# A change to a kernel

A Trainium2 kernel in raw Bass. Each change is traced through the code before it is run; then its result is given, and at the end why.

## The inputs

From the reference program:

~~~python
kernel_name = 'mk_gnn_resnorm_d2_gnn_r8_5ea9e6'
~~~

The reference program's inputs, by name, type and shape:

~~~text
x: float32 [12500, 64]
src: int32 [400000]
dst: int32 [400000]
L0_gnn_W: float32 [64, 128]
L0_gnn_b: float32 [64]
L0_gnn_gamma: float32 [64]
L0_gnn_beta: float32 [64]
L1_gnn_Ws1: float32 [64, 64]
L1_gnn_Wd1: float32 [64, 64]
L1_gnn_as1: float32 [2, 32]
L1_gnn_ad1: float32 [2, 32]
L1_gnn_b1: float32 [64]
L1_gnn_Ws2: float32 [64, 64]
L1_gnn_Wd2: float32 [64, 64]
L1_gnn_as2: float32 [2, 32]
L1_gnn_ad2: float32 [2, 32]
L1_gnn_b2: float32 [64]
L1_gnn_Ws3: float32 [64, 64]
L1_gnn_Wd3: float32 [64, 64]
L1_gnn_as3: float32 [2, 32]
L1_gnn_ad3: float32 [2, 32]
L1_gnn_b3: float32 [64]
~~~

## The kernel

This version passes the check below. Parts that the changes do not touch are left out, as marked.

~~~python
from contextlib import ExitStack
import numpy as np
import concourse.bass as bass
from concourse import mybir
P = 128
N, E, C, H, CH = 12500, 400000, 64, 2, 32
EPP = E // P
J = 25
SLOTS = 5
ITER = EPP // (J * SLOTS)
JI = J * SLOTS
CHUNKS = EPP // J
NPP = 98
NPAD = NPP * P
LASTN = N - (P - 1) * NPP
GN = 7
GROUPS = NPP // GN
PAIRS = GROUPS // 2
ROW = C + 4
SW = H * (CH + 1)
# ... lines 21 to 26 stand in the diff
BN_EPS, LN_EPS = 1e-5, 1e-5
# ... lines 28 to 34 stand in the diff
        def sb(name, shape, dt=f32):
            return ctx.enter_context(nc.sbuf_tensor(name, shape, dt))
        def ps(name, shape):
            return ctx.enter_context(nc.psum_tensor(name, shape, f32))
        def sem(name):
            return ctx.enter_context(nc.semaphore(name))
        def dram(name, shape, dt=f32):
            return nc.dram_tensor(name, shape, dt, kind="Internal").ap()
        table = dram("table", (NPAD, ROW))
        dst_term = dram("dst_term", (NPAD, C))
        sums = dram("sums", (E, ROW))
# ... lines 46 to 56 stand in the diff
        F = sb("F", [P, SW * J1])
        S = sb("S", [P, SW * J1])
        stage_rows = sb("stage_rows", [P, J, ROW])
        ein = sb("ein", [P, C * J])
        z = sb("z", [P, C * J])
        z2 = sb("z2", [P, C * J])
        run_max = sb("run_max", [P, H, J1])
        logit0 = sb("logit0", [P, H, J])
        logit = sb("logit", [P, H, J])
        exps = sb("exps", [P, 2, H, J])
# ... lines 67 to 72 stand in the diff
        mean = sb("mean", [P, GN])
        var = sb("var", [P, GN])
        hT = sb("hT", [C, GN * P])
        tstage = sb("tstage", [P, 2, GN * ROW])
        astage = sb("astage", [P, 2, GN * C])
        end_ids = sb("end_ids", [P, NPP + 2 * GN], i32)
        start_ids = sb("start_ids", [P, NPP], i32)
        end_ring = sb("end_ring", [P, 2, GN], i32)
        start_ring = sb("start_ring", [P, 2, GN], i32)
        has = sb("has", [P, NPP])
        first_ids = sb("first_ids", [P, 1], i32)
        patch_ids = sb("patch_ids", [P, 1], i32)
        first_rows = sb("first_rows", [P, ROW])
# ... lines 86 to 92 stand in the diff
        adb = sb("adb", [C, LAYERS, C])
        wcat = sb("wcat", [C, LAYERS, ROW])
        wl = sb("wl", [C, ROW])
        biasb = sb("biasb", [P, LAYERS, C])
        b0b = sb("b0b", [P, C])
        gammab = sb("gammab", [P, C])
# ... lines 99 to 101 left out
        bn = sb("bn", [P, 2, C])
        bn_s = sb("bn_s", [P, C])
        bn_t = sb("bn_t", [P, C])
        prev_i = sb("prev_i", [P, 1], i32)
# ... lines 106 to 123 stand in the diff
        sum_row = sb("sum_row", [SW, P + 1])
        tail_row = sb("tail_row", [SW, 2, P])
        patch = sb("patch", [P, ROW])
        pmax = sb("pmax", [P, 3, SW])
# ... lines 128 to 140 stand in the diff
        stage2 = rows[:, 3 * CW:3 * CW + J * ROW].rearrange("p (j r) -> p j r", r=ROW)
        in2 = rows[:, 3 * CW + J * ROW:3 * CW + J * ROW + C * J]
        conv_in, conv_u = (ein[:, :], in2), (z[:, :], z2[:, :])
        conv_x, conv_f, conv_s = (X[:, :], X2), (F[:, :], F2), (S[:, :], S2)
        conv_st = (stage_rows[:, :, :], stage2)
        X4 = X[:, :].rearrange("p (h c j) -> p h c j", h=H, j=J1)
        F4 = F[:, :].rearrange("p (h c j) -> p h c j", h=H, j=J1)
        S3 = S[:, :].rearrange("p (c j) -> p c j", j=J1)
        X3 = X[:, :].rearrange("p (c j) -> p c j", j=J1)
        F3 = F[:, :].rearrange("p (c j) -> p c j", j=J1)
        z3 = z[:, :].rearrange("p (c j) -> p c j", j=J)
        z23 = z2[:, :].rearrange("p (c j) -> p c j", j=J)
        ein_jc = ein[:, :].rearrange("p (j c) -> p j c", c=C)
        node4 = [node_rows[:, k, :].rearrange("p (n r) -> p n r", r=ROW) for k in range(2)]
# ... lines 155 to 171 stand in the diff
        conv_gathered = [sem(f"conv_gathered{k}") for k in range(SLOTS)]
        gat_gathered = [sem(f"gat_gathered{k}") for k in range(SLOTS)]
        ein_loaded, msgs_stored = sem("ein_loaded"), sem("msgs_stored")
# ... lines 175 to 179 left out
        nodes_fetched = [sem(f"nodes_fetched{k}") for k in range(2)]
        patch_gathered, patch_scattered = sem("patch_gathered"), sem("patch_scattered")
        out_stored = sem("out_stored")
# ... lines 183 to 191 stand in the diff
        h_ready, h_T, hT_ready, projected, staged = (
            sem(n) for n in ("h_ready", "h_T", "hT_ready", "projected", "staged"))
        stage_free = [sem(f"stage_free{k}") for k in range(2)]
# ... lines 195 to 209 left out
        x_p = x[0:(P - 1) * NPP, :].rearrange("(p i) c -> p i c", i=NPP)
        out_p = out[0:(P - 1) * NPP, :].rearrange("(p i) c -> p i c", i=NPP)
        PARTS = ((0, 112), (112, P - 1))
        table_p = table.rearrange("(p i) r -> p i r", i=NPP)
        dterm_p = dst_term.rearrange("(p i) r -> p i r", i=NPP)
        sums_p = sums.rearrange("(p j) r -> p j r", j=EPP)
# ... lines 216 to 222 stand in the diff
            def held(s, v):
                sp.wait_ge(s, v)
                sp.sem_inc(sp_turn, 1)
            sp.dma_start(dst_i, dst_p).then_inc(in_dst, 16)
# ... lines 227 to 234 stand in the diff
            sp.dma_start(w0[:, :], W0).then_inc(in_w0, 16)
            for t, v in ((b0b, b0), (gammab, gamma), (betab, beta)):
                sp.dma_start(t[:, :], v.partition_broadcast(P)).then_inc(in_w0, 16)
            sp.dma_start(src_ids[:, 0:EPP], src.rearrange("(p j) -> p j", j=EPP)).then_inc(in_src, 16)
            sp.dma_start(src_ids[:, EPP:EPP + JI], src.rearrange("(p j) -> p j", j=EPP)[:, 0:JI]).then_inc(in_src, 16)
# ... lines 240 to 250 left out
            def write_table(stage, h0):
                with sp.Fori(0, PAIRS) as it:
                    for k in range(2):
                        held(staged, 2 * (h0 + it) + k + 2)
                        sp.dma_start(table_p[:, bass.ds((2 * it + k) * GN, GN), :], tst[k]).then_inc(table_written[k], 16)
                        if stage == 0:
                            sp.dma_start(dterm_p[:, bass.ds((2 * it + k) * GN, GN), :], ast[k]).then_inc(table_written[k], 16)
                    for k in range(2):
                        done = h0 + it + 1
                        held(table_written[k], 32 * (it + 1) if stage == 0 else 16 * (done + PAIRS))
                        if stage > 0:
                            held(starts_scattered[k], 16 * GN * (done - PAIRS))
                        sp.sem_inc(stage_free[k], 1)
            write_table(0, 0)
            def load_terms(it, k):
                sp.dma_start(ast[k], dterm_p[:, bass.ds((2 * it + k) * GN, GN), :]).then_inc(terms_loaded[k], 16)
            for k in range(2):
                load_terms(0, k)
            with sp.Fori(1, PAIRS) as it:
                for k in range(2):
                    held(terms_scattered[k], 16 * GN * it)
# ... lines 272 to 277 left out
            with sp.Fori(0, CHUNKS) as c:
                held(ein_free, c + 1)
                sp.dma_start(ein[:, :], convd_p[:, bass.ds(c * (J * C), J * C)]).then_inc(ein_loaded, 16)
                held(z_ready, c + 1)
                sp.dma_start(msgs[bass.ds(c, 1), :, :].rearrange("a p n -> (a p) n"), z[:, :]).then_inc(msgs_stored, 16)
                held(msgs_stored, 16 * (c + 1))
                sp.sem_inc(z_free, 1)
            def load_msgs(c, k):
                sp.dma_start(conv_in[k], msgs[bass.ds(c, 1), :, :].rearrange("a p n -> (a p) n")).then_inc(msgs_loaded[k], 16)
            def store_sums(K, row0, k):
                held(rows_staged, K + 3)
                sp.dma_start(sums_p[:, bass.ds(row0, J), :], conv_st[k]).then_inc(sums_stored[k], 16)
            def sums_are_stored(k, uses):
# ... lines 291 to 300 stand in the diff
            conv_step(0, 0, True)
            with sp.Fori(0, CHUNKS // 2 - 1) as it:
                conv_step(2 * it + 1, 1, True)
# ... lines 304 to 311 left out
            def gat_layer(L):
                write_table(1, (L + 1) * PAIRS)
                held(firsts_gathered, 16 * (L + 2))
                with nc.allow_non_contiguous_dma(reason="two values per partition"):
                    sp.dma_start(gatd_p[:, 0:1, :].rearrange("p a r -> p (a r)"), first_rows[:, C + 2:ROW]).then_inc(firsts_written, 16)
                held(firsts_written, 16 * (L + 2))
                with sp.Fori(0, ITER) as it:
                    held(alpha_free, L * ITER + it + 1)
                    sp.dma_start(alpha_raw[:, :, :], gatd_p[:, bass.ds(it * JI, JI), :]).then_inc(alpha_loaded, 16)
                    for b in range(SLOTS):
                        K = (L + 1) * CHUNKS + it * SLOTS + b
                        store_sums(K, it * JI + b * J, 0)
# ... lines 324 to 326 left out
            half = NPP // 2
            for n, (a, b) in enumerate(((0, half), (half, NPP))):
                sp.wait_ge(out_ready, (n + 1) * GROUPS // 2)
                for lo, hi in PARTS:
                    sp.dma_start(out_p[lo:hi, a:b, :], feats[lo:hi, a:b, :]).then_inc(out_stored, 16)
                e = min(b, LASTN)
                sp.dma_start(out[(P - 1) * NPP + a:(P - 1) * NPP + e, :].rearrange("(a i) c -> a i c", a=1),
                             feats[P - 1:P, a:e, :]).then_inc(out_stored, 16)
            sp.wait_ge(out_stored, 96)
        @block.gpsimd
        def _(pool):
            def at(col):
                return bass.IndirectOffsetOnAxis(ap=col, axis=0)
            def gather(out_, table_, col):
                return pool.indirect_dma_start(out=out_, out_offset=None, in_=table_, in_offset=at(col))
            def scatter(table_, col, in_):
# ... lines 343 to 371 stand in the diff
                for n in range(GN):
                    scatter(target, start_ring[:, k, n:n + 1], values[:, n, :]).then_inc(scattered[k], 16)
            def table_done(uses):
                for k in range(2):
                    pool.wait_ge(stage_free[k], uses + 1)
                pool.sem_inc(pool_turn, 1)
            def gather_firsts(source, width):
                gather(first_rows[:, 0:width], source, first_ids[:, 0:1]).then_inc(firsts_gathered, 16)
            def edge_turn(gathered, K0, it, fills=()):
                for b in range(SLOTS):
                    pool.wait_ge(slot_ready, K0 + it * SLOTS + b + 1)
                    pool.sem_inc(pool_turn, 1)
                    for j in range(J):
                        gather(slot_rows[:, b, j, :], table, ring_ids[:, b * J + j:b * J + j + 1])\
                            .then_inc(gathered[b], 16)
                    for n in fills[b::SLOTS]:
                        zero_fill(n)
            def complete_first_rows(t):
                pool.wait_ge(sums_free, (t + 1) * CHUNKS + 2)
                pool.sem_inc(pool_turn, 1)
                gather(patch[:, :], sums, patch_ids[:, 0:1]).then_inc(patch_gathered, 16)
                pool.wait_ge(patch_ready, t + 1)
                pool.sem_inc(pool_turn, 1)
                scatter(sums, patch_ids[:, 0:1], patch[:, :]).then_inc(patch_scattered, 16)
                pool.wait_ge(patch_scattered, 16 * (t + 1))
                pool.sem_inc(pool_turn, 1)
            def fetch_nodes(t, it, k):
                pool.wait_ge(node_ids, t * (GROUPS + 2) + 2 * it + k + 1)
                pool.sem_inc(pool_turn, 1)
                for n in range(GN):
                    gather(node4[k][:, n, :], sums, end_ring[:, k, n:n + 1]).then_inc(nodes_fetched[k], 16)
# ... lines 403 to 409 stand in the diff
                    pool.wait_ge(terms_loaded[k], 16 * (it + 1))
                    pool.sem_inc(pool_turn, 1)
                    pool.wait_ge(starts_ready, 2 * it + k + 1)
                    pool.sem_inc(pool_turn, 1)
                    scatter_starts(k, conv_dst, ast[k], terms_scattered)
            with pool.Fori(1, ITER) as it:
                edge_turn(conv_gathered, 0, it)
            def shift(c, k, n):
                pool.wait_ge(msgs_loaded[k], 16 * (n + 1))
                pool.sem_inc(pool_turn, 1)
                pool.wait_ge(conv_u_free, c + 1)
                pool.tensor_tensor(conv_u[k].rearrange("p (c j) -> p c j", j=J),
                                   conv_in[k].rearrange("p (c j) -> p c j", j=J),
                                   bn_t[:, :, None].to_broadcast([P, C, J]), ALU.add).then_inc(shifted, 1)
# ... lines 424 to 428 left out
            with pool.Fori(0, LAYERS) as L:
                complete_first_rows(L)
                def scatter_alphas(it, k):
                    pool.wait_ge(staged, (L + 1) * GROUPS + 2 * it + k + 2)
                    pool.sem_inc(pool_turn, 1)
                    scatter_starts(k, gat_dst, tst[k][:, :, C + 2:ROW], starts_scattered)
# ... lines 435 to 443 left out
                gather_firsts(table, ROW)
                with pool.Fori(0, ITER) as it:
                    edge_turn(gat_gathered, (L + 1) * CHUNKS, it)
# ... lines 447 to 451 left out
        def _(act):
            def held(s, v):
                act.wait_ge(s, v)
                act.sem_inc(act_turn, 1)
            act.sem_inc(staged, 1)
            act.sem_inc(ein_free, 1)
            act.sem_inc(rows_staged, 2)
            act.wait_ge(in_x, 48)
            def project(stage, h0):
# ... lines 461 to 482 stand in the diff
            def tails(t):
                act.wait_ge(tail_in, 2 * t + 1)
# ... lines 485 to 490 stand in the diff
                nc.scalar.copy(start_ring[:, k, :], start_ids[:, k * GN:(k + 1) * GN]).then_inc(starts_ready, 1)
            with act.Fori(1, PAIRS) as it:
                for k in range(2):
                    held(terms_scattered[k], 16 * GN * it)
                    nc.scalar.copy(start_ring[:, k, :], start_ids[:, bass.ds((2 * it + k) * GN, GN)]).then_inc(starts_ready, 1)
            with act.Fori(0, CHUNKS) as c:
                act.wait_ge(ein_loaded, 16 * (c + 1))
                act.sem_inc(act_turn, 1)
                held(X_free, c + 1)
                nc.scalar.copy(F3[:, 0:C, 1:J1], keep[:, None, bass.ds(c * J, J)].to_broadcast([P, C, J]))
                nc.scalar.copy(X3[:, 0:C, 1:J1], ein_jc.rearrange("p j c -> p c j")).then_inc(X_ready, 1)
# ... lines 502 to 504 left out
            def decay(c, k):
                held(conv_sum, c + 1)
                nc.scalar.copy(conv_f[k].rearrange("p (c j) -> p c j", j=J1)[:, :, 1:J1],
                               keep[:, None, bass.ds(c * J, J)].to_broadcast([P, SW, J])).then_inc(conv_F, 1)
            def stage_sums(c, k):
# ... lines 510 to 512 left out
                nc.scalar.copy(conv_st[k][:, :, 0:SW],
# ... lines 514 to 521 left out
            def gat_pass(L):
                with act.Fori(0, ITER) as it:
                    for b in range(SLOTS):
                        K = L * CHUNKS + it * SLOTS + b
                        act.wait_ge(exps_in, K + 1)
                        for h in range(H):
                            nc.scalar.activation(F4[:, h, :, 1:J1],
                                                 exps[:, 0, h, None, :].to_broadcast([P, CH + 1, J]), ACT.Exp)
# ... lines 530 to 533 left out
                        nc.scalar.copy(stage_rows[:, :, SW:ROW], run_max[:, :, 1:J1].rearrange("p h j -> p j h"))
                        nc.scalar.copy(stage_rows[:, :, 0:SW], S3[:, :, 1:J1].rearrange("p c j -> p j c")).then_inc(rows_staged, 1)
# ... lines 536 to 546 left out
        def _(pe):
            pe.wait_ge(in_w0, 64)
            pe.wait_ge(consts_ready, 1)
# ... lines 550 to 566 stand in the diff
                        last.then_inc(h_T, 1)
                        pe.wait_ge(staged, q + 1)
                        pe.sem_inc(pe_turn, 1)
                        pe.wait_ge(hT_ready, q + 1)
# ... lines 571 to 578 stand in the diff
                pe.sem_inc(pe_turn, 1)
                for k in range(2):
                    last = nc.tensor.transpose(pR[0:SW, k * P:(k + 1) * P], ends[:, k, :], ident[:, :])
                last.then_inc(ends_T, 1)
                pe.wait_ge(carry_ready, t + 1)
                pe.sem_inc(pe_turn, 1)
                nc.tensor.transpose(pB[:, 0:SW], sum_row[:, 0:P], ident[0:SW, 0:SW])
                nc.tensor.transpose(pB[:, P:P + SW], max_row[:, 0:P], ident[0:SW, 0:SW]).then_inc(carry_T, 1)
            project(0, 0)
            pe.wait_ge(stat_ready, 1)
            nc.tensor.matmul(pS[:, 0:2 * C], ones[:, :], stat[:, :, :].rearrange("p a c -> p (a c)"),
# ... lines 590 to 595 left out
        def _(dve):
            v = nc.vector
            def bc(ap, shape):
                return ap.to_broadcast(shape)
# ... lines 600 to 621 stand in the diff
            dve.drain()
            v.tensor_tensor(flags[:, 3:4], flags[:, 0:1], flags[:, 1:2], ALU.mult)
            v.tensor_scalar(reset[:, :], keep[:, :], BIG, BIG, ALU.mult, ALU.subtract)
            v.tensor_copy(flags[:, 5:6], edge0[:, :])
            dve.drain()
            v.scalar_tensor_tensor(flags[:, 4:5], flags[:, 2:3], -1.0, flags[:, 5:6], ALU.add, ALU.add)
            v.tensor_scalar(flags[:, 3:4], flags[:, 3:4], BIG, BIG, ALU.mult, ALU.subtract)
# ... lines 629 to 699 stand in the diff
            v.tensor_scalar(tmp_none[:, :], query[:, 1:NPP + 1], float(E), None, ALU.add)
            dve.drain()
            v.memset(end_ids[:, NPP:NPP + 2 * GN], 0.0)
            v.tensor_copy(end_ids[:, 0:NPP], tmp_end[:, :])
            v.tensor_tensor(tmp_start[:, :], count[:, 0:NPP], tmp_none[:, :], ALU.subtract)
            dve.drain()
            v.tensor_tensor(tmp_start[:, :], tmp_start[:, :], has[:, :], ALU.mult)
            dve.drain()
            v.tensor_tensor(tmp_start[:, :], tmp_start[:, :], tmp_none[:, :], ALU.add)
            dve.drain()
            v.tensor_copy(start_ids[:, :], tmp_start[:, :]).then_inc(ids_ready, 1)
            dve.wait_ge(flag_T, 1)
            v.tensor_copy(reset_row[:, :], pR[0:SW, 0:P])
            dve.wait_ge(in_w, 16 * 5 * LAYERS)
            v.tensor_tensor(asb[:, :, :], ws[:, :, :], asb[:, :, :], ALU.mult)
            v.tensor_tensor(adb[:, :, :], wd[:, :, :], adb[:, :, :], ALU.mult)
            v.tensor_copy(wcat[:, :, 0:C], ws[:, :, :])
            dve.drain()
            v.tensor_reduce(wcat[:, :, C:C + 2], asb[:, :, :].rearrange("k l (h c) -> k l h c", h=H), AX, ALU.add)
            v.tensor_reduce(wcat[:, :, C + 2:ROW], adb[:, :, :].rearrange("k l (h c) -> k l h c", h=H), AX, ALU.add)
            for buf in (X, F, S, max_row, sum_row):
# ... lines 721 to 725 left out
            with dve.Fori(0, ITER) as it:
                for b in range(SLOTS):
# ... lines 728 to 731 left out
                    v.tensor_tensor_scan(S[:, 0:C * J1], F[:, 0:C * J1], X[:, 0:C * J1], 0.0, ALU.mult, ALU.add)\
                        .then_inc(X_free, 1)
                    dve.drain()
                    dve.wait_ge(conv_gathered[b], ONE_STEP * (it + 1))
                    dve.sem_inc(dve_turn, 1)
                    dve.wait_ge(z_free, c + 1)
                    v.tensor_tensor(z3, S3[:, 0:C, 1:J1], slot_rows[:, b, :, 0:C].rearrange("p j c -> p c j"),
                                    ALU.add).then_inc(z_ready, 1)
                    dve.drain()
                    v.tensor_copy(ring_ids[:, b * J:(b + 1) * J], src_ids[:, bass.ds((it + 1) * JI + b * J, J)])\
                        .then_inc(slot_ready, 1)
                    v.tensor_tensor(z2[:, :], z[:, :], z[:, :], ALU.mult)
                    v.tensor_reduce(part[:, 0, :], z3, AX, ALU.add)
                    dve.drain()
                    v.tensor_reduce(part[:, 1, :], z23, AX, ALU.add)
                    dve.drain()
                    v.tensor_tensor(stat[:, :, :], stat[:, :, :], part[:, :, :], ALU.add)
            dve.drain().then_inc(stat_ready, 1)
            dve.wait_ge(stat_summed, 1)
            v.tensor_scalar(bn[:, :, :].rearrange("p a c -> p (a c)"), pS[:, 0:2 * C], 1.0 / E, None, ALU.mult)
            v.tensor_tensor(b0b[:, :], b0b[:, :], sign[:, :], ALU.mult)
            v.tensor_tensor(gammab[:, :], gammab[:, :], sign[:, :], ALU.mult)
            dve.drain()
            v.tensor_tensor(part[:, 0, :], bn[:, 0, :], bn[:, 0, :], ALU.mult)
            v.tensor_tensor(part[:, 1, :], bn[:, 0, :], b0b[:, :], ALU.add)
            dve.drain()
            v.tensor_tensor(part[:, 0, :], bn[:, 1, :], part[:, 0, :], ALU.subtract)
            v.tensor_tensor(part[:, 1, :], b0b[:, :], part[:, 1, :], ALU.subtract)
            dve.drain()
            v.tensor_scalar(part[:, 0, :], part[:, 0, :], 0.0, BN_EPS, ALU.max, ALU.add)
# ... lines 762 to 765 left out
            v.tensor_tensor(bn_s[:, :], part[:, 0, :], gammab[:, :], ALU.mult)
# ... lines 767 to 782 left out
            def conv_step(c, k):
# ... lines 784 to 789 left out
                for h in range(H):
                    uh = u3[:, h * CH:(h + 1) * CH, :]
                    last = v.scalar_tensor_tensor(x4[:, h, 0:CH, 1:J1], uh, SLOPE0, uh, ALU.mult, ALU.max)
                last.then_inc(conv_u_free, 1)
# ... lines 794 to 797 left out
                v.tensor_tensor_scan(conv_s[k], conv_f[k], xk, 0.0, ALU.mult, ALU.add).then_inc(conv_sum, 1)
# ... lines 799 to 805 left out
            def complete_first_rows(t):
                last_row = stage_rows[:, J - 1, :]
                v.tensor_copy(ends[:, 0, :], last_row[:, 0:SW])
                for h in range(H):
                    last = v.tensor_copy(ends[:, 1, h * (CH + 1):(h + 1) * (CH + 1)],
                                         bc(last_row[:, SW + h:SW + h + 1], [P, CH + 1]))
                last.then_inc(ends_ready, 1)
# ... lines 813 to 818 left out
                v.tensor_tensor(tail_row[:, 0, :], tail_row[:, 0, :], max_row[:, 1:P + 1], ALU.subtract).then_inc(tail_in, 1)
# ... lines 820 to 834 left out
                v.tensor_tensor(pexp[:, 1, :], pmax[:, 1, :], pmax[:, 2, :], ALU.subtract).then_inc(tail_in, 1)
# ... lines 836 to 839 left out
                v.tensor_tensor(patch[:, 0:SW], pexp[:, 0, :], pexp[:, 1, :], ALU.add).then_inc(patch_ready, 1)
            def put_ids(g, k):
                v.tensor_copy(end_ring[:, k, :], end_ids[:, bass.ds(g * GN, GN)]).then_inc(node_ids, 1)
            def node_means(t, it, k, q):
# ... lines 844 to 852 left out
                if q is not None:
                    dve.wait_ge(h_T, q + 1)
# ... lines 855 to 859 left out
            def layer_norm(g, i, target):
                mine = feats[:, bass.ds(g * GN, GN), :]
# ... lines 862 to 873 left out
                v.tensor_scalar(var[:, :], var[:, :], 1.0 / C, LN_EPS, ALU.mult, ALU.add).then_inc(var_ready, 1)
# ... lines 875 to 879 left out
            def gat_pass(L):
                with dve.Fori(0, ITER) as it:
                    dve.drain()
                    dve.wait_ge(alpha_loaded, 16 * (L * ITER + it + 1))
                    v.tensor_copy(alpha_e[:, :, 0:1], alpha_e[:, :, JI:JI + 1])
                    dve.drain()
                    for h in range(H):
                        last = v.tensor_tensor_scan(alpha_e[:, h, 1:JI + 1], keep[:, bass.ds(it * JI, JI)],
                                                    alpha_raw[:, :, h], alpha_e[:, h, 0:1], ALU.mult, ALU.add)
                    last.then_inc(alpha_free, 1)
                    dve.drain()
                    for b in range(SLOTS):
                        K = L * CHUNKS + it * SLOTS + b
                        dve.wait_ge(gat_gathered[b], ONE_STEP * (L * ITER + it + 1))
# ... lines 894 to 918 left out
                        v.tensor_tensor_scan(S[:, :], F[:, :], X[:, :], 0.0, ALU.mult, ALU.add).then_inc(gat_sum, 1)
# ... lines 920 to 931 left out
            def after_conv(it, k):
# ... lines 933 to 938 left out
                v.tensor_copy(feats[:, bass.ds((2 * it + k) * GN, GN), :], hg[:, :, :]).then_inc(h_ready, 1)
# ... lines 940 to 943 left out
            with dve.Fori(1, LAYERS) as L:
# ... lines 945 to 948 left out
                def after_gat(it, k):
# ... lines 950 to 953 left out
                    v.tensor_scalar(hg[:, :, :], hg2[:, :, :], 0.0, None, ALU.max).then_inc(h_ready, 1)
# ... lines 955 to 978 left out
~~~

## The check

Each version is built for the chip and then run in the instruction-level simulator with its race detector on. The run must end, and the outputs must be finite and agree with the reference within bounds. A version can fail by a data race, a semaphore race, a deadlock, NaN or inf, wrong values, a read of memory that it has not written, or a refusal by the build. The simulator fills memory that was never written with NaN and refuses most reads of bytes that still belong to an earlier tile.

## Change 1, to the kernel above

~~~diff
--- before.py
+++ after.py
@@ -21,6 +21,8 @@
 J1 = J + 1
 QB, QS = 11, 3
 QN = QB * QS
+BL = 125
+BPP = EPP // BL
 LAYERS = 3
 BIG = 3.0e38
 TINY = 1.0e-30
@@ -28,7 +30,7 @@
 SLOPE0, SLOPE1 = 0.3, 0.2
 ONE_STEP = J * 16
 def build(nc, x, src, dst, W0, b0, gamma, beta, Ws, Wd, a_s, a_d, bias, out):
-    f32, i32 = mybir.dt.float32, mybir.dt.int32
+    f32, i32, bf16 = mybir.dt.float32, mybir.dt.int32, mybir.dt.bfloat16
     ALU, ACT, AX = mybir.AluOpType, mybir.ActivationFunctionType, mybir.AxisListType.X
     ctx = ExitStack()
     with ctx:
@@ -46,11 +48,10 @@
         conv_dst = dram("conv_dst", (E + NPAD, C))
         gat_dst = dram("gat_dst", (E + NPAD, 2))
         msgs = dram("msgs", (CHUNKS, P, C * J))
-        samples = dram("samples", (P, EPP // J))
         src_ids = sb("src_ids", [P, EPP + JI], i32)
         keep = sb("keep", [P, EPP])
         reset = sb("reset", [P, EPP])
-        feats = sb("feats", [P, NPP, C])
+        feats_pad = sb("feats_pad", [P, (NPP + GN) * C])
         rows = sb("rows", [P, SLOTS * J * ROW])
         ring_ids = sb("ring_ids", [P, JI], i32)
         X = sb("X", [P, SW * J1])
@@ -67,6 +68,7 @@
         alpha_raw = sb("alpha_raw", [P, JI, 2])
         alpha_e = sb("alpha_e", [P, H, JI + 1])
         node_rows = sb("node_rows", [P, 2, GN * ROW])
+        feats = feats_pad[:, 0:NPP * C].rearrange("p (n c) -> p n c", c=C)
         hg = sb("hg", [P, GN, C])
         hg2 = sb("hg2", [P, GN, C])
         rden = sb("rden", [P, GN, H])
@@ -86,7 +88,7 @@
         ident = sb("ident", [P, P])
         ones = sb("ones", [P, P])
         w0 = sb("w0", [C, 2 * C])
-        rhs0 = sb("rhs0", [C, 2 * C])
+        rhs0 = sb("rhs0", [C, ROW + C])
         ws = sb("ws", [C, LAYERS, C])
         wd = sb("wd", [C, LAYERS, C])
         asb = sb("asb", [C, LAYERS, C])
@@ -106,18 +108,22 @@
         flags = sb("flags", [P, 6])
         edge0 = sb("edge0", [P, 1], i32)
         sign = sb("sign", [P, C])
+        places = sb("places", [P, NPP])
         tmp_end, tmp_none, tmp_start = (sb(n, [P, NPP]) for n in ("tmp_end", "tmp_none", "tmp_start"))
         sq = sb("sq", [P, GN, C])
         bias_l = sb("bias_l", [P, C])
-        first_row = sb("first_row", [P, P])
+        tri = sb("tri", [P, P])
+        steps = sb("steps", [P, P])
+        before = sb("before", [P, 1])
+        hist = sb("hist", [P, NPP + 1])
         query = sb("query", [P, NPP + 1 + QN])
         count = sb("count", [P, NPP + 1])
         qi = sb("qi", [P, NPP + 1 + QN], i32)
-        blk = sb("blk", [P, QN])
-        sub = sb("sub", [P, QN])
+        blk = sb("blk", [P, NPP + 1 + QN])
         cnt = sb("cnt", [P, QB])
         blk_i = sb("blk_i", [P, QN], i32)
-        sub_i = sb("sub_i", [P, QN], i32)
+        step_i = sb("step_i", [P, P], i32)
+        owner, within = sb("owner", [P, BPP]), sb("within", [P, BPP])
         reset_row = sb("reset_row", [SW, P])
         ends = sb("ends", [P, 2, SW])
         max_row = sb("max_row", [SW, P + 1])
@@ -128,13 +134,13 @@
         pexp = sb("pexp", [P, 2, SW])
         dst_i = rows[:, 0:EPP].bitcast(i32)
         D = rows[:, EPP:2 * EPP]
-        samp = ein[:, 0:EPP // J]
-        got2 = [rows[:, k * QB * P:(k + 1) * QB * P].rearrange("p (q k) -> p q k", k=P) for k in range(QS)]
-        rest = rows[:, QS * QB * P:]
-        cmp_b = rest[:, 0:QB * P].rearrange("p (q k) -> p q k", k=P)
-        got3 = [rest[:, QB * P + k * QB * J:QB * P + (k + 1) * QB * J].bitcast(i32).rearrange("p (q k) -> p q k", k=J)
-                for k in range(QS)]
-        got3f = z2[:, 0:QB * J].rearrange("p (q k) -> p q k", k=J)
+        got = [rows[:, a:a + QB * BL].bitcast(i32).rearrange("p (q k) -> p q k", k=BL)
+               for a in (0, QB * BL, 2 * EPP)]
+        got_f = X[:, 0:QB * BL].rearrange("p (q k) -> p q k", k=BL)
+        cmp_b = ein[:, 0:QB * BL].rearrange("p (q k) -> p q k", k=BL)
+        hot_p = F[:, :].bitcast(bf16)[:, 0:BPP * P].rearrange("p (t q) -> p t q", q=P)
+        hot_i = S[:, :].bitcast(bf16)[:, 0:BPP * NPP].rearrange("p (t i) -> p t i", i=NPP)
+        wide = ein[:, :], X[:, :]
         slot_rows = rows[:, :].rearrange("p (s j r) -> p s j r", s=SLOTS, r=ROW)
         CW = SW * J1
         X2, F2, S2 = (rows[:, n * CW:(n + 1) * CW] for n in range(3))
@@ -155,17 +161,15 @@
         tst = [tstage[:, k, :].rearrange("p (n r) -> p n r", r=ROW) for k in range(2)]
         ast = [astage[:, k, :].rearrange("p (n r) -> p n r", r=C) for k in range(2)]
         pT = ps("pT", [P, 2, 512])
-        pP = ps("pP", [P, 512])
-        pA = ps("pA", [P, 512])
+        pP = ps("pP", [P, 3, 512])
+        conv_p6 = pP[:, 0:2, 0:3 * (ROW + C)].rearrange("p m (n r) -> p m n r", n=3)
         pR = ps("pR", [P, 512])
         pB = ps("pB", [P, 512])
         pS = ps("pS", [P, 512])
         in_dst, in_prev, in_src, in_x, in_w0, in_w = (
             sem(n) for n in ("in_dst", "in_prev", "in_src", "in_x", "in_w0", "in_w"))
         zero_filled = sem("zero_filled")
-        samples_in = sem("samples_in")
-        searched2 = [sem(f"searched2_{k}") for k in range(QS)]
-        searched3 = [sem(f"searched3_{k}") for k in range(QS)]
+        searched = [sem(f"searched{k}") for k in range(QS)]
         table_written = [sem(f"table_written{k}") for k in range(2)]
         starts_scattered = [sem(f"starts_scattered{k}") for k in range(2)]
         firsts_gathered, firsts_written = sem("firsts_gathered"), sem("firsts_written")
@@ -183,9 +187,9 @@
         zeros_ready, consts_ready, clears_done, conv_ready = (
             sem(n) for n in ("zeros_ready", "consts_ready", "clears_done", "conv_ready"))
         w0_T, w0_ready, wcat_ready = sem("w0_T"), sem("w0_ready"), sem("wcat_ready")
-        dst_ready, firstrow_ready = sem("dst_ready"), sem("firstrow_ready")
-        samples_ready = sem("samples_ready")
-        search2_ready, search3_ready, ids_ready = sem("search2_ready"), sem("search3_ready"), sem("ids_ready")
+        hot_ready, hist_ready, totals_ready, before_ready = (
+            sem(n) for n in ("hot_ready", "hist_ready", "totals_ready", "before_ready"))
+        search_ready, ids_ready = sem("search_ready"), sem("ids_ready")
         flag_ready, flag_T = sem("flag_ready"), sem("flag_T")
         pool_turn = sem("pool_turn")
         sp_turn, act_turn, pe_turn, dve_turn = (sem(n) for n in ("sp_turn", "act_turn", "pe_turn", "dve_turn"))
@@ -216,7 +220,7 @@
         convd_p = conv_dst[0:E, :].rearrange("(p j) r -> p (j r)", j=EPP)
         gatd_p = gat_dst[0:E, :].rearrange("(p j) r -> p j r", j=EPP)
         dst_p = dst.rearrange("(p j) -> p j", j=EPP)
-        dst_blocks = dst.rearrange("(b k) -> b k", k=J)
+        dst_blocks = dst.rearrange("(b k) -> b k", k=BL)
         block = ctx.enter_context(nc.Block())
         @block.sync
         def _(sp):
@@ -227,8 +231,6 @@
             sp.wait_ge(clears_done, 1)
             with nc.allow_non_contiguous_dma(reason="one id per partition"):
                 sp.dma_start(prev_i[1:P, :], dst_p[0:P - 1, EPP - 1:EPP]).then_inc(in_prev, 16)
-            sp.wait_ge(samples_ready, 1)
-            sp.dma_start(samples, samp).then_inc(samples_in, 16)
             for lo, hi in PARTS:
                 sp.dma_start(feats[lo:hi, :, :], x_p[lo:hi, :, :]).then_inc(in_x, 16)
             sp.dma_start(feats[P - 1:P, 0:LASTN, :], x[(P - 1) * NPP:N, :].rearrange("(a i) c -> a i c", a=1)).then_inc(in_x, 16)
@@ -291,10 +293,10 @@
                 held(sums_stored[k], 16 * uses)
                 sp.sem_inc(sums_free, 1)
             def conv_step(c, k, more):
-                store_sums(c, c * J, k)
                 if more:
                     held(shifted, c + 1)
                     load_msgs(c + 2, k)
+                store_sums(c, c * J, k)
             load_msgs(0, 0)
             sp.wait_ge(conv_ready, 1)
             load_msgs(1, 1)
@@ -343,29 +345,26 @@
                 return pool.indirect_dma_start(out=table_, out_offset=at(col), in_=in_, in_offset=None)
             pool.memset(ident[:, :], 0.0)
             pool.iota(qi[:, :], pattern=[[1, NPP + 1 + QN]], base=-1, channel_multiplier=NPP)
+            pool.memset(tri[:, :], 1.0)
+            pool.iota(step_i[:, :], pattern=[[NPP, P]], base=0, channel_multiplier=0)
             pool.iota(edge0[:, :], pattern=[[1, 1]], base=0, channel_multiplier=EPP)
             pool.drain()
             pool.affine_select(out=ident[:, :], in_=ident[:, :], compare_op=ALU.not_equal, fill=1.0, base=0,
-                               pattern=[[-1, P]], channel_multiplier=1).then_inc(consts_ready, 1)
-            pool.wait_ge(samples_in, 16)
+                               pattern=[[-1, P]], channel_multiplier=1)
+            pool.affine_select(out=tri[:, :], in_=tri[:, :], compare_op=ALU.is_gt, fill=0.0, base=0,
+                               pattern=[[1, P]], channel_multiplier=-1).then_inc(consts_ready, 1)
             def zero_fill(n):
                 pool.dma_start(convd_p[:, bass.ds(n * (JI * C), JI * C)].rearrange("p (a n) -> p a n", a=SLOTS),
                                z[:, None, :].to_broadcast([P, SLOTS, J * C])).then_inc(zero_filled, 16)
-            FILLS = 4
+            FILLS = 3
             pool.wait_ge(zeros_ready, 1)
             with pool.Fori(0, (NPP + 1) // QN) as it:
                 for k in range(QS):
-                    pool.wait_ge(search2_ready, it * QS + k + 1)
+                    pool.wait_ge(search_ready, it * QS + k + 1)
                     pool.sem_inc(pool_turn, 1)
                     for q in range(QB):
-                        gather(got2[k][:, q, 0:EPP // J], samples, blk_i[:, k * QB + q:k * QB + q + 1]).then_inc(searched2[k], 16)
-                for k in range(QS):
-                    pool.wait_ge(search3_ready, it * QS + k + 1)
-                    pool.sem_inc(pool_turn, 1)
-                    for q in range(QB):
-                        gather(got3[k][:, q, :], dst_blocks, sub_i[:, k * QB + q:k * QB + q + 1]).then_inc(searched3[k], 16)
-                for n in range(FILLS):
-                    zero_fill(it * FILLS + n)
+                        gather(got[k][:, q, :], dst_blocks, blk_i[:, k * QB + q:k * QB + q + 1]).then_inc(searched[k], 16)
+                    zero_fill(it * FILLS + k)
             pool.dma_start(gatd_p[:, :, :].rearrange("p (a j) r -> p a (j r)", a=5),
                            z[:, None, 0:EPP * 2 // 5].to_broadcast([P, 5, EPP * 2 // 5])).then_inc(zero_filled, 16)
             def scatter_starts(k, target, values, scattered):
@@ -403,7 +402,7 @@
             table_done(PAIRS)
             pool.wait_ge(search_done, 1)
             gather_firsts(dst_term, C)
-            edge_turn(conv_gathered, 0, 0, range(FILLS * (NPP + 1) // QN, ITER))
+            edge_turn(conv_gathered, 0, 0, range(FILLS * ((NPP + 1) // QN), ITER))
             pool.wait_ge(zero_filled, 16 * (ITER + 1))
             with pool.Fori(0, PAIRS) as it:
                 for k in range(2):
@@ -461,22 +460,26 @@
                 with act.Fori(0, PAIRS) as it:
                     for k in range(2):
                         q = 2 * (h0 + it) + k
-                        if stage == 0:
-                            held(h_T, q + 1)
-                            nc.scalar.copy(hg[:, :, :], feats[:, bass.ds(q * GN, GN), :]).then_inc(h_ready, 1)
                         if stage == 1:
                             deviation(2 * it + k)
                         act.wait_ge(h_T, q + 2)
                         nc.scalar.copy(hT[:, 0:4 * P], pT[0:C, 0, 0:4 * P])
                         nc.scalar.copy(hT[:, 4 * P:GN * P], pT[0:C, 1, 0:3 * P]).then_inc(hT_ready, 1)
+                        if stage == 0:
+                            nc.scalar.copy(hg[:, :, :], feats_pad[:, bass.ds((q + 1) * GN * C, GN * C)]
+                                           .rearrange("p (n c) -> p n c", c=C)).then_inc(h_ready, 1)
                         act.wait_ge(projected, q + 1)
                         act.sem_inc(act_turn, 1)
                         held(stage_free[k], h0 + it + 1)
                         if stage > 0:
                             nc.scalar.copy(start_ring[:, k, :], start_ids[:, bass.ds((2 * it + k) * GN, GN)])
                         else:
-                            nc.scalar.copy(ast[k], pA[:, 0:GN * C].rearrange("p (n r) -> p n r", r=C))
-                        nc.scalar.copy(tst[k], pP[:, 0:GN * ROW].rearrange("p (n r) -> p n r", r=ROW)).then_inc(staged, 1)
+                            for out_, a, b in ((tst[k], 0, ROW), (ast[k], ROW, ROW + C)):
+                                nc.scalar.copy(out_[:, 0:6, :].rearrange("p (m n) r -> p m n r", n=3), conv_p6[:, :, :, a:b])
+                                last = nc.scalar.copy(out_[:, 6, :], pP[:, 2, a:b])
+                            last.then_inc(staged, 1)
+                            continue
+                        nc.scalar.copy(tst[k], pP[:, 0, 0:GN * ROW].rearrange("p (n r) -> p n r", r=ROW)).then_inc(staged, 1)
             def deviation(i):
                 act.wait_ge(var_ready, i + 1)
                 nc.scalar.activation(var[:, :], var[:, :], ACT.Sqrt).then_inc(dev_ready, 1)
@@ -485,6 +488,7 @@
                 nc.scalar.activation(tail_row[:, :, :], tail_row[:, :, :], ACT.Exp).then_inc(tail_exp, 1)
                 act.wait_ge(tail_in, 2 * t + 2)
                 nc.scalar.activation(pexp[:, :, :], pexp[:, :, :], ACT.Exp).then_inc(tail_exp, 1)
+            nc.scalar.copy(hg[:, :, :], feats_pad[:, 0:GN * C].rearrange("p (n c) -> p n c", c=C)).then_inc(h_ready, 1)
             project(0, 0)
             act.wait_ge(ids_ready, 1)
             for k in range(2):
@@ -550,17 +554,21 @@
             for k in range(2):
                 last = nc.tensor.transpose(pT[0:C, 0, k * C:(k + 1) * C], w0[:, k * C:(k + 1) * C], ident[0:C, 0:C])
             last.then_inc(w0_T, 1)
-            pe.wait_ge(dst_ready, 1)
-            nc.tensor.matmul(pR[:, 0:P], first_row[:, :], ident[:, :], start=True, stop=True).then_inc(firstrow_ready, 1)
             pe.wait_ge(flag_ready, 1)
             nc.tensor.transpose(pR[0:SW, 0:P], ends[:, 0, :], ident[:, :]).then_inc(flag_T, 1)
             pe.sem_inc(h_T, 1)
             pe.wait_ge(w0_ready, 1)
+            pe.wait_ge(hot_ready, 1)
+            for t in range(BPP):
+                last = nc.tensor.matmul(pS[:, 0:NPP], hot_p[:, t, :], hot_i[:, t, :], start=(t == 0), stop=(t == BPP - 1))
+            last.then_inc(hist_ready, 1)
+            pe.wait_ge(totals_ready, 1)
+            nc.tensor.matmul(pS[:, 128:129], tri[:, :], hist[:, NPP:NPP + 1], start=True, stop=True).then_inc(before_ready, 1)
             def project(stage, h0):
                 with pe.Fori(0, PAIRS) as it:
                     for k in range(2):
                         q = 2 * (h0 + it) + k
-                        pe.wait_ge(h_ready, q + 1)
+                        pe.wait_ge(h_ready, q + 1 + (stage > 0))
                         pe.sem_inc(pe_turn, 1)
                         for n in range(GN):
                             last = nc.tensor.transpose(pT[0:C, n // 4, (n % 4) * P:(n % 4 + 1) * P], hg[:, n, :], ident[:, :])
@@ -571,8 +579,10 @@
                         for n in range(GN):
                             lhsT = hT[:, n * P:(n + 1) * P]
                             if stage == 0:
-                                nc.tensor.matmul(pA[:, n * C:(n + 1) * C], lhsT, rhs0[:, C:2 * C], start=True, stop=True)
-                            last = nc.tensor.matmul(pP[:, n * ROW:(n + 1) * ROW], lhsT, wl[:, :], start=True, stop=True)
+                                o = (n % 3) * (ROW + C)
+                                last = nc.tensor.matmul(pP[:, n // 3, o:o + ROW + C], lhsT, rhs0[:, :], start=True, stop=True)
+                            else:
+                                last = nc.tensor.matmul(pP[:, 0, n * ROW:(n + 1) * ROW], lhsT, wl[:, :], start=True, stop=True)
                         last.then_inc(projected, 1)
             def tails(t):
                 pe.wait_ge(ends_ready, t + 1)
@@ -600,22 +610,68 @@
             v.memset(z[:, :], 0.0).then_inc(zeros_ready, 1)
             v.memset(prev_i[:, :], -1)
             v.memset(feats[96:P, LASTN:NPP, :], 0.0)
+            v.memset(feats_pad[:, NPP * C:], 0.0)
             dve.drain().then_inc(clears_done, 1)
             v.memset(ones[:, :], 1.0)
             dve.wait_ge(in_dst, 16)
             v.tensor_copy(D, dst_i)
             dve.drain()
-            v.tensor_copy(samp, D[:, 0:EPP:J]).then_inc(samples_ready, 1)
-            v.tensor_copy(first_row[:, :], bc(D[:, 0:1], [P, P])).then_inc(dst_ready, 1)
             v.tensor_copy(first_ids[:, :], D[:, 0:1])
+            dve.wait_ge(consts_ready, 1)
+            v.tensor_copy(query[:, :], qi[:, :])
+            v.tensor_copy(steps[:, :], step_i[:, :])
+            dve.drain()
+            firsts = D[:, 0:EPP:BL]
+            for lo, hi in ((0, BPP // 2), (BPP // 2, BPP)):
+                n = hi - lo
+                w = wide[lo > 0][:, 0:n * P].rearrange("p (t q) -> p t q", q=P)
+                v.tensor_tensor(w, firsts[:, lo:hi, None].to_broadcast([P, n, P]),
+                                steps[:, None, :].to_broadcast([P, n, P]), ALU.is_ge)
+                dve.drain()
+                v.tensor_reduce(owner[:, lo:hi], w, AX, ALU.add)
+            dve.drain()
+            v.tensor_scalar(owner[:, :], owner[:, :], -1.0, float(NPP), ALU.add, ALU.mult)
+            dve.drain()
+            v.tensor_tensor(within[:, :], firsts, owner[:, :], ALU.subtract)
+            v.tensor_tensor(hot_p, owner[:, :, None].to_broadcast([P, BPP, P]),
+                            steps[:, None, :].to_broadcast([P, BPP, P]), ALU.is_equal)
+            dve.drain()
+            v.tensor_scalar(places[:, :], query[:, 1:NPP + 1], query[:, 1:2], None, ALU.subtract)
+            dve.drain()
+            v.tensor_tensor(hot_i, within[:, :, None].to_broadcast([P, BPP, NPP]),
+                            places[:, None, :].to_broadcast([P, BPP, NPP]), ALU.is_equal).then_inc(hot_ready, 1)
+            dve.wait_ge(in_w0, 64)
+            v.tensor_scalar(sign[:, :], gammab[:, :], 0.0, None, ALU.is_ge)
+            dve.drain()
+            v.tensor_scalar(sign[:, :], sign[:, :], 2.0, 1.0, ALU.mult, ALU.subtract)
+            dve.drain()
+            dve.wait_ge(w0_T, 1)
+            v.tensor_tensor(rhs0[:, 0:C], pT[0:C, 0, C:2 * C], sign[0:C, :], ALU.mult)
+            v.tensor_tensor(rhs0[:, ROW:ROW + C], pT[0:C, 0, 0:C], sign[0:C, :], ALU.mult)
+            v.memset(rhs0[:, C:ROW], 0.0)
+            dve.drain()
+            v.tensor_tensor(rhs0[:, ROW:ROW + C], rhs0[:, ROW:ROW + C], rhs0[:, 0:C], ALU.subtract).then_inc(w0_ready, 1)
+            v.memset(hist[:, 0:1], 0.0)
+            v.memset(has[:, :], 1.0)
+            dve.drain()
+            dve.wait_ge(hist_ready, 1)
+            v.tensor_tensor_scan(hist[:, 1:NPP + 1], has[:, :], pS[:, 0:NPP], 0.0, ALU.mult, ALU.add).then_inc(totals_ready, 1)
+            dve.wait_ge(before_ready, 1)
+            v.tensor_copy(before[:, :], pS[:, 128:129])
+            v.memset(blk[:, NPP + 1:], 0.0)
+            dve.drain()
+            v.tensor_scalar(blk[:, 0:NPP + 1], hist[:, :], before[:, 0:1], 1.0, ALU.add, ALU.subtract)
+            dve.drain()
+            v.tensor_scalar(blk[:, 0:NPP + 1], blk[:, 0:NPP + 1], 0.0, None, ALU.max)
+            dve.drain()
+            for k in range(QS):
+                v.tensor_copy(blk_i[:, k * QB:(k + 1) * QB], blk[:, k * QB:(k + 1) * QB]).then_inc(search_ready, 1)
             v.tensor_tensor(keep[:, 1:EPP], D[:, 1:EPP], D[:, 0:EPP - 1], ALU.is_equal)
             v.memset(keep[:, 0:1], 0.0)
             v.tensor_scalar(reset[:, :], D, D[:, 0:1], None, ALU.is_equal)
             v.tensor_tensor(flags[:, 1:2], D[:, 0:1], D[:, EPP - 1:EPP], ALU.is_equal)
             dve.wait_ge(in_prev, 16)
             v.tensor_copy(flags[:, 4:5], prev_i[:, :])
-            dve.wait_ge(consts_ready, 1)
-            v.tensor_copy(query[:, :], qi[:, :])
             dve.drain()
             v.tensor_tensor(flags[:, 0:1], D[:, 0:1], flags[:, 4:5], ALU.is_equal)
             v.tensor_reduce(flags[:, 2:3], reset[:, :], AX, ALU.add)
@@ -629,71 +685,24 @@
             v.tensor_scalar(flags[:, 0:1], flags[:, 0:1], BIG, BIG, ALU.mult, ALU.subtract)
             dve.drain()
             v.tensor_copy(patch_ids[:, :], flags[:, 4:5])
-            def among_firsts(base, k):
-                mine = query[:, bass.ds(base + k * QB, QB)]
-                my = slice(k * QB, (k + 1) * QB)
-                v.tensor_tensor(cmp_b, mine[:, :, None].to_broadcast([P, QB, P]),
-                                first_row[:, None, :].to_broadcast([P, QB, P]), ALU.is_ge)
-                dve.drain()
-                v.tensor_reduce(cnt[:, :], cmp_b, AX, ALU.add)
-                dve.drain()
-                v.tensor_scalar(blk[:, my], cnt[:, :], -1.0, 0.0, ALU.add, ALU.max)
-                dve.drain()
-                v.tensor_copy(blk_i[:, my], blk[:, my]).then_inc(search2_ready, 1)
-            def among_samples(base, it, k):
-                mine = query[:, bass.ds(base + k * QB, QB)]
-                my = slice(k * QB, (k + 1) * QB)
-                dve.wait_ge(searched2[k], 16 * QB * (it + 1))
-                v.tensor_tensor(cmp_b[:, :, 0:EPP // J], mine[:, :, None].to_broadcast([P, QB, EPP // J]),
-                                got2[k][:, :, 0:EPP // J], ALU.is_ge)
-                dve.drain()
-                v.tensor_reduce(cnt[:, :], cmp_b[:, :, 0:EPP // J], AX, ALU.add)
-                dve.drain()
-                v.tensor_scalar(cnt[:, :], cnt[:, :], -1.0, 0.0, ALU.add, ALU.max)
-                dve.drain()
-                v.scalar_tensor_tensor(sub[:, my], blk[:, my], float(EPP // J), cnt[:, :], ALU.mult, ALU.add)
-                dve.drain()
-                v.tensor_copy(sub_i[:, my], sub[:, my]).then_inc(search3_ready, 1)
-            def among_ids(base, it, k):
-                mine = query[:, bass.ds(base + k * QB, QB)]
-                my = slice(k * QB, (k + 1) * QB)
-                dve.wait_ge(searched3[k], 16 * QB * (it + 1))
-                v.tensor_copy(got3f, got3[k])
-                dve.drain()
-                v.tensor_tensor(cmp_b[:, :, 0:J], mine[:, :, None].to_broadcast([P, QB, J]), got3f, ALU.is_ge)
-                dve.drain()
-                v.tensor_reduce(cnt[:, :], cmp_b[:, :, 0:J], AX, ALU.add)
-                dve.drain()
-                v.scalar_tensor_tensor(count[:, bass.ds(base + k * QB, QB)], sub[:, my], float(J), cnt[:, :],
-                                       ALU.mult, ALU.add)
-                dve.drain()
             dve.wait_ge(in_src, 32)
             v.tensor_copy(ring_ids[:, :], src_ids[:, 0:JI]).then_inc(slot_ready, SLOTS)
-            dve.wait_ge(firstrow_ready, 1)
-            v.tensor_copy(first_row[:, :], pR[:, 0:P])
-            dve.drain()
             v.tensor_copy(ends[:, 0, :], bc(flags[:, 3:4], [P, SW])).then_inc(flag_ready, 1)
-            for k in range(QS):
-                among_firsts(0, k)
-            dve.wait_ge(in_w0, 64)
-            v.tensor_scalar(sign[:, :], gammab[:, :], 0.0, None, ALU.is_ge)
-            dve.drain()
-            v.tensor_scalar(sign[:, :], sign[:, :], 2.0, 1.0, ALU.mult, ALU.subtract)
-            dve.drain()
-            dve.wait_ge(w0_T, 1)
-            v.tensor_tensor(rhs0[:, 0:C], pT[0:C, 0, C:2 * C], sign[0:C, :], ALU.mult)
-            v.tensor_tensor(rhs0[:, C:2 * C], pT[0:C, 0, 0:C], sign[0:C, :], ALU.mult)
-            v.memset(wl[:, C:ROW], 0.0)
-            dve.drain()
-            v.tensor_copy(wl[:, 0:C], rhs0[:, 0:C])
-            v.tensor_tensor(rhs0[:, C:2 * C], rhs0[:, C:2 * C], rhs0[:, 0:C], ALU.subtract).then_inc(w0_ready, 1)
             with dve.Fori(0, (NPP + 1) // QN) as it:
                 for k in range(QS):
-                    among_samples(it * QN, it, k)
-                for k in range(QS):
-                    among_firsts(it * QN + QN, k)
-                for k in range(QS):
-                    among_ids(it * QN, it, k)
+                    my = slice(k * QB, (k + 1) * QB)
+                    dve.wait_ge(searched[k], 16 * QB * (it + 1))
+                    v.tensor_copy(got_f, got[k])
+                    dve.drain()
+                    v.tensor_tensor(cmp_b, query[:, bass.ds(it * QN + k * QB, QB)][:, :, None].to_broadcast([P, QB, BL]),
+                                    got_f, ALU.is_ge)
+                    v.tensor_copy(blk_i[:, my], blk[:, bass.ds((it + 1) * QN + k * QB, QB)]).then_inc(search_ready, 1)
+                    dve.drain()
+                    v.tensor_reduce(cnt[:, :], cmp_b, AX, ALU.add)
+                    dve.drain()
+                    v.scalar_tensor_tensor(count[:, bass.ds(it * QN + k * QB, QB)], blk[:, bass.ds(it * QN + k * QB, QB)],
+                                           float(BL), cnt[:, :], ALU.mult, ALU.add)
+                    dve.drain()
             dve.drain().then_inc(search_done, 1)
             v.tensor_tensor(has[:, :], count[:, 1:NPP + 1], count[:, 0:NPP], ALU.is_gt)
             v.tensor_scalar(tmp_end[:, :], count[:, 1:NPP + 1], -1.0, 0.0, ALU.add, ALU.max)
~~~

### Trace

1. Hunks in order.
   - Constants: adds BL=125, BPP=3125/125=25, and a bf16 name.
   - DRAM `samples` goes; `feats` becomes a view of `feats_pad` [P, 105*64].
   - `rhs0` grows to [64, 132].
   - New SBUF: `places`, `tri`, `steps`, `before`, `hist`, `step_i`, `owner`, `within`. `blk` widens to 132; `first_row`, `sub`, `sub_i` go.
   - Overlays: `got` in `rows`, `got_f` in X, `cmp_b` in `ein`, `hot_p` in F, `hot_i` in S, `wide` in `ein` and X.
   - PSUM: `pP` becomes three banks, `pA` goes.
   - Semaphores: `samples_*`, `dst_ready`, `firstrow_ready` and the two-level search set go; `hot_ready`, `hist_ready`, `totals_ready`, `before_ready`, `search_ready`, `searched` come.
   - SP: samples DMA removed; `store_sums` moves after the `shifted` wait in `conv_step`.
   - Pool: builds `tri`, `step_i`; one gather round per k; FILLS=3.
   - ACT: stage 0 projection is fed one step ahead, reading `feats_pad` and `conv_p6`.
   - PE: 25 histogram matmuls, a prefix matmul and a 132-column projection.
   - DVE: histogram code ahead of the flag code, single-level search after it.

2. Space. PSUM: pT 2 + pP 3 + pR, pB, pS = 8 banks, exactly the eight available. SBUF growth: 1792 (`feats_pad`) + 16 + 392 + 512 (`steps`) + 512 (`step_i`) + about 1000 small, less about 264, so under 4 KiB. The large printed buffers come to about 165 KB, far from the usable 208 KiB. Nothing suggests a space refusal.

3. Overlay sizes. F and S hold 66*26=1716 floats, or 3432 bf16. `hot_p` needs 25*128=3200; `hot_i` needs 25*98=2450. `wide`: 12*128=1536 of 1600 in `ein`, 13*128=1664 of 1716 in X. `got` ends at 6250+1375=7625 of 8500; `got_f` and `cmp_b` use 1375. All lie inside.

4. Does a gather into `got[0]` or `got[1]` (columns 0 to 2749) destroy ids still wanted? They lie on `dst_i` (0 to 3124). `v.tensor_copy(D, dst_i)` followed by a drain precedes the first `search_ready` increment, and later code reads D at 3125 to 6249. `got[2]` starts at 6250. The drain after the copy settles that.

5. Histogram arithmetic. `steps[q]`=98q; `owner` counts q with first >= 98q, minus one, times 98. `query[:,1]`=98p, so `places` is 0..97. A block whose first id is 205 gives owner 196 (q=2) and within 9. `tri` keeps 1 where q-p > 0, so the matmul sums totals of earlier partitions. `blk[i]`=hist[i]+before-1, clamped at 0: the index of the last block whose first id is at most 98p+i-1. The queries are 99=3*33, and columns 99 to 131 are zeroed. The values are sound, provided the matmuls run.

6. Prefix matmul into `pS[:, 128:129]`, same bank as the histogram. The Trainium skill's PSUM page says `first_mm` clears bits, not data, and the scan that reads columns 0 to 97 has already incremented `totals_ready`, for which PE waits. No bank conflict there.

7. Waits between PE and DVE at start. PE in program order after the `w0` transposes:
   - `last.then_inc(w0_T, 1)`
   - `pe.wait_ge(flag_ready, 1)`, then the transpose incrementing `flag_T`
   - `pe.sem_inc(h_T, 1)`, `pe.wait_ge(w0_ready, 1)`
   - `pe.wait_ge(hot_ready, 1)`, 25 matmuls, `last.then_inc(hist_ready, 1)`
   - `pe.wait_ge(totals_ready, 1)`, prefix matmul, `before_ready`.

8. Who raises `flag_ready`? `v.tensor_copy(ends[:, 0, :], bc(flags[:, 3:4], [P, SW])).then_inc(flag_ready, 1)` on DVE. DVE in program order:
   - `wait_ge(in_dst, 16)` and `wait_ge(consts_ready, 1)`, served by SP and Pool
   - `hot_ready` becomes 1
   - `wait_ge(in_w0, 64)` is met by SP; `wait_ge(w0_T, 1)` is met, as PE raises it before its flag wait
   - `w0_ready` becomes 1
   - `dve.wait_ge(hist_ready, 1)`
   - scan, `totals_ready`, `wait_ge(before_ready, 1)`, `blk`, three `search_ready`
   - `keep`, `reset`, `flags`, `wait_ge(in_prev, 16)`, `patch_ids`
   - `wait_ge(in_src, 32)`, `ring_ids`, and only then the `ends` copy with `flag_ready`.

9. Values at the stop. PE is held at `flag_ready` = 0, wanting 1. DVE is held at `hist_ready` = 0, wanting 1. `hot_ready` = 1 and `w0_ready` = 1, but PE has not reached those waits. `hist_ready` needs the matmuls behind PE's flag wait; `flag_ready` needs the copy behind DVE's histogram wait. That is a cycle of two.

10. Can PE pass its wait by reordering? The Trainium skill's TensorE page allows only LDWEIGHTS to be pulled ahead of in-flight matmuls; the matmuls stay in program order. Each engine has its own instruction stream, so the wait holds everything behind it. Could another engine raise `flag_ready`? The increment hangs on the write of `ends` from `flags`, which DVE alone makes, and no other printed line increments it. In the earlier version DVE copied `ends` before any wait served by PE work behind the flag transpose (`firstrow_ready` came ahead of it), so the cycle is new with this move.

11. Other engines at that moment. Pool waits at `search_ready` 1 with 0; ACT waits at `h_T` 2 with 0, since `pe.sem_inc(h_T, 1)` is also behind the flag wait; SP waits for `staged` 2. None of them can release the pair.

12. Remaining places, briefly. The stage 0 lookahead reads `feats_pad` at (q+1)*448; for q=13 that is columns 6272 to 6719, the pad zeroed before `clears_done`, on which SP waits ahead of the feature DMAs that ACT awaits through `in_x`. `conv_p6` uses 3*132=396 of 512 columns per bank. FILLS: 3 iterations of 3 leave `range(9, 25)`, and 9+16+1=26 increments match 16*(ITER+1) with ITER=25. In `conv_step` the `shifted` increment comes from Pool, and its wait now stands before the store; part of that chain is left out. All of this but the early setup lies beyond the stop.

13. Weighing. The accesses ahead of the stop (`wide`, `hot_p`, `hot_i`, `rhs0`) are separated by drains or semaphores, so no earlier race or unwritten read stands out. The cycle `flag_ready` / `hist_ready` is independent of timing and is met near the start on every schedule. The forecast is a deadlock, with PE and DVE waiting on each other.

Verdict before the run: it deadlocks (chance of passing: 2 in 100).

### Result

The version deadlocked.

~~~text
DeadlockException: Deadlock detected!
simulate(): machine quiescent with 12 timeline(s) still parked — deadlock:
  Core 0: PE waits for DVE, DVE waits for PE.
  The program has branches, so an instruction said to be still to come may never run.
  Core 0: PE is stuck at I-2774 (Matmult, kernel.py:558): flag_ready (Sem155) is 0 and must be >= 1. DVE I-3019 (TensorCopy, kernel.py:690) would add 1, but comes 31 instructions after I-2986, where DVE is stuck.
  Core 0: DVE is stuck at I-2986 (TensorScalarPtr, kernel.py:658): hist_ready (Sem150) is 0 and must be >= 1. PE I-2802 (Matmult, kernel.py:563) would add 1, but comes 27 instructions after I-2774, where PE is stuck.
  Core 0: ACT is stuck at I-2305 (TensorCopy, kernel.py:466): h_T (Sem163) is 0 and must be >= 2. PE I-2775 (EventSemaphore, just before kernel.py:563) would add 1, but com
~~~

## Trying a fix

Steps 7 to 10 of the trace already found this fault. The message agrees: PE waits for `flag_ready` (0, must be >= 1) and DVE for `hist_ready` (0, must be >= 1). Its ACT line is cut. PE must run the histogram and prefix matmuls before the flag wait, since `flag_T` is wanted only after `ids_ready`.

~~~diff
--- before.py
+++ after.py
@@ -555,6 +555,4 @@
                 last = nc.tensor.transpose(pT[0:C, 0, k * C:(k + 1) * C], w0[:, k * C:(k + 1) * C], ident[0:C, 0:C])
             last.then_inc(w0_T, 1)
-            pe.wait_ge(flag_ready, 1)
-            nc.tensor.transpose(pR[0:SW, 0:P], ends[:, 0, :], ident[:, :]).then_inc(flag_T, 1)
             pe.sem_inc(h_T, 1)
             pe.wait_ge(w0_ready, 1)
@@ -565,4 +563,6 @@
             pe.wait_ge(totals_ready, 1)
             nc.tensor.matmul(pS[:, 128:129], tri[:, :], hist[:, NPP:NPP + 1], start=True, stop=True).then_inc(before_ready, 1)
+            pe.wait_ge(flag_ready, 1)
+            nc.tensor.transpose(pR[0:SW, 0:P], ends[:, 0, :], ident[:, :]).then_inc(flag_T, 1)
             def project(stage, h0):
                 with pe.Fori(0, PAIRS) as it:
~~~

PE now raises `hist_ready` and `before_ready` before it waits for `flag_ready`, in the order in which DVE needs them. DVE then reaches the `ends` copy with waits on SP alone. The transpose writes `pR`, a different bank from `pS`, and DVE reads it only after `flag_T`. The risk lies in what the stop hid: the search, the `hg` lookahead whose `h_ready` total must be 15, and the moved `store_sums`, partly behind left-out lines. A pass is likely. Chance of passing: 79 in 100.

The patched version passed the check.

The run confirms that moving the flag wait and its transpose behind `before_ready` breaks the cycle, and that nothing else in this version fails the check; the patched version was not run on a chip. The patch cures the fault and undoes no part of the change. The word "must" in the try is too strong: the cycle would also be broken if DVE made the `ends` copy, with the flag work that it needs, ahead of its wait for `hist_ready`. It gives up the early place of the flag transpose, which can no longer run ahead of the histogram matmuls. No other printed place needs mending. The moved `store_sums` was not tested alone, so it is not proven.

## Why change 1 failed

The deciding rule comes from the code: each engine runs its own stream in order, and a wait can never be met when its only increment lies behind a wait of another engine whose own increment lies behind the first wait. Before the change, `firstrow_ready` was the only semaphore of PE that DVE awaited ahead of the `ends` copy.

A chip would hang too: the Trainium skill's page on hangs lists unsatisfiable semaphore waits as a cause.

The trace in hindsight. The forecast was right. Steps 7 to 9 decided it, with the two program orders and the values at the stop. Step 10 correctly finds what protected the earlier order and why reordering cannot help.

The recounts of steps 2, 3 and 12 hold: eight PSUM banks, SBUF growth of 3956 bytes, overlays inside their buffers, and 9+16+1=26 fills.

Step 11's place for SP (`staged` 2) rests on an omitted stretch after `in_src`; its place for ACT agrees with the message. Step 12 left the `conv_step` chain open because lines are left out; the patched version keeps that order and passes in the simulator. No second fault showed.

To carry over. When a change adds or moves a wait of one engine on another, list each engine's waits and increments in program order, and check that no increment which is needed, directly or through further engines, before the new wait can be answered stands behind that wait.
